# A change to a kernel

A Trainium2 kernel in raw Bass. Each change is traced through the code before it is run; then its result is given, and at the end why.

## The inputs

From the reference program:

~~~python
kernel_name = 'mk_vit_tower_cls_d2_tok_img1024_r4_108501'
~~~

The reference program's inputs, by name, type and shape:

~~~text
x: float32 [8, 1, 512, 256]
cls_tok: float32 [1, 1, 256]
L0_tok_w_qkv: float32 [768, 256]
L0_tok_b_qkv: float32 [768]
L0_tok_w_out: float32 [256, 256]
L0_tok_b_out: float32 [256]
L0_attn_W_alpha_w: float32 [256, 256]
L0_attn_W_alpha_b: float32 [256]
L0_attn_W_B_w: float32 [256, 256]
L0_attn_W_B_b: float32 [256]
L0_attn_W_C_w: float32 [256, 256]
L0_attn_W_C_b: float32 [256]
L0_attn_D_param: float32 [256]
L0_attn_ln_w: float32 [256]
L0_attn_ln_b: float32 [256]
L0_ffn_w1: float32 [1024, 256]
L0_ffn_conv_w: float32 [1024, 1, 3]
L0_ffn_conv_b: float32 [1024]
L0_ffn_w2: float32 [256, 1024]
L1_attn_W_in: float32 [1024, 256]
L1_attn_conv_w: float32 [512, 1, 4]
L1_attn_conv_b: float32 [512]
L1_attn_A_log: float32 [512, 16]
L1_attn_W_dt: float32 [512, 64]
L1_attn_b_dt: float32 [512]
L1_attn_W_B: float32 [16, 256]
L1_attn_W_C: float32 [16, 256]
L1_attn_W_out: float32 [256, 512]
L1_ffn_w_gate: float32 [1024, 256]
L1_ffn_w_up: float32 [1024, 256]
L1_ffn_w_down: float32 [256, 1024]
~~~

## The kernel

This version passes the check below. Parts that the changes do not touch are left out, as marked.

~~~python
from contextlib import ExitStack
import numpy as np
import concourse.bass as bass
from concourse import mybir
F32 = mybir.dt.float32
BF16 = mybir.dt.bfloat16
ALU = mybir.AluOpType
ACT = mybir.ActivationFunctionType
AX_X = mybir.AxisListType.X
RMAX = bass.bass_isa.ReduceOp.max
RADD = bass.bass_isa.ReduceOp.add
B, S, D = 8, 512, 256
T = S + 1
P = 128
KT = D // P
H, HD = 16, 16
HG = 4
NG = H // HG
QT = S // P
HID = 1024
HT = HID // P
DI, NS, DTR = 512, 16, 64
DT = DI // P
PAIR = 2
TURNS = B // PAIR
EPS = 1e-5
QMAX = 127.0
ROUND = 1.5 * 2.0 ** 23
SPLIT = T // 2 + 1
BANK = 512
ROWS_MAX = 6 * HD
KROWS = ROWS_MAX + 3
Q_PARTS = (0, 0, 1, 0, 1, 2)
K_PARTS = (0, 1, 0, 2, 1, 0)
VEC = {}
# ... lines 36 to 41 left out
NVEC = _n
SETUP_POOL = 6
SETUP_DVE = 5 + 5 + 2 + 15 + 1
Q_STEPS = (3, 3, 4, 5)
def plan_fills():
    order = []
    def each(*names):
        for p in range(PAIR):
            order.extend((n, p) for n in names)
    def ln(q):
        each(f"mean{q}")
        each(f"var{q}")
# ... lines 54 to 72 left out
FILLS = {}
for _i, _f in enumerate(plan_fills()):
    FILLS[_f] = (_i % 4, _i // 4)
NFILL = [sum(1 for s, _ in FILLS.values() if s == k) for k in range(4)]
NGRP = PAIR * NG
HEADS = PAIR * H
LAG_ST, LAG_PV = 6, 10
STEPS = HEADS + LAG_PV
O_STEP = LAG_PV + H + 2
def plan_units():
    u = []
    for s in range(STEPS):
        if s >= HG and s % HG == 0 and s <= HEADS:
            u.append(("M", s // HG - 1))
        if s < HEADS:
            u += [("S", s, t) for t in range(QT)]
        if s == O_STEP:
            u += [("O", 0, 0), ("O", 0, 1)]
    u += [("O", 1, 0), ("O", 1, 1)]
    return u
UNITS = {k: i for i, k in enumerate(plan_units())}
def build(nc, x, w, scratch, out):
    with ExitStack() as ctx:
        def sb(name, shape, dt=F32):
            return ctx.enter_context(nc.sbuf_tensor(name, shape, dt))
        sems = {}
        class Signal:
            def __init__(self, name, per):
                self.sem = ctx.enter_context(nc.semaphore(name))
                self.per, self.seen, self.name = per, 0, name
                sems[name] = self
            def by(self, ins, n=1):
                self.seen += n
                return ins.then_inc(self.sem, n)
            def wait(self, eng, k):
                assert 0 < k <= self.per, (self.name, k)
                eng.wait_ge(self.sem, k)
# ... lines 110 to 147 left out
        def big8(p, n):
            o = p * 2 * W8 + n * W8
            return big[:, o:o + W8].rearrange("p (c t) -> p c t", c=HT)
        def big_un(p):
            o = p * 2 * W8
            return big[:, o:o + KT * T].rearrange("p (c t) -> p c t", c=KT)
        def big_sq(p):
            o = p * 2 * W8 + KT * T
            return big[:, o:o + KT * T].rearrange("p (c t) -> p c t", c=KT)
        def big4(p, n):
            o = p * 2 * W8 + 2 * KT * T + n * DT * T
            return big[:, o:o + DT * T].rearrange("p (c t) -> p c t", c=DT)
        def mid2(p, n):
            o = p * 4 * DT * T + n * KT * T
            return mid[:, o:o + KT * T].rearrange("p (c t) -> p c t", c=KT)
        def mid1(p, n):
            o = p * 4 * DT * T + n * T
            return mid[:, o:o + T]
        def mid4(p, n):
            o = p * 4 * DT * T + n * DT * T
            return mid[:, o:o + DT * T].rearrange("p (c t) -> p c t", c=DT)
        def mid_bf(p, n, c):
            o = p * 4 * DT * T + n * KT * T
            return mid[:, o:o + c * T // 2 + c % 2].bitcast(BF16)[:, 0:c * T].rearrange("p (c t) -> p c t", c=c)
        W4 = DT * T
        def st(n, i):
            o = ((0, 2, 5)[n] + i % (2, 3, 2)[n]) * W4
            return big[:, o:o + W4].rearrange("p (c t) -> p c t", c=DT)
        def c_row(i):
            o = 7 * W4 + (i % 2) * T
            return big[:, o:o + T]
        psum = ctx.enter_context(nc.psum_tensor("psum", [P, 8 * BANK], F32))
        def slot(name, p, rows=P):
            s, _ = FILLS[name, p]
            o = s * 2 * BANK + BANK - SPLIT
            return psum[0:rows, o:o + T]
        def flat_slot(name, p):
            s, _ = FILLS[name, p]
            return psum[:, s * 2 * BANK:s * 2 * BANK + BANK]
        def unit(key):
            b = UNITS[key] % 3
            return psum[:, b * BANK:(b + 1) * BANK]
        def st_unit(v):
            o = (3 + 2 * (v % 2)) * BANK
            return psum[:, o:o + 2 * BANK].rearrange("p (k q) -> p k q", k=2)
        pv_bank = psum[:, 7 * BANK:8 * BANK]
        Y0 = 254
        y_psum = psum[:, Y0:Y0 + W4]
        Y_CUTS = [0] + [k * BANK - Y0 for k in range(1, 5)] + [W4]
        B0 = 6 * BANK - SPLIT
        b_psum = psum[:, B0:B0 + T]
        c_psum = psum[:, 7 * BANK:8 * BANK]
        turn_start = ctx.enter_context(nc.semaphore("turn_start"))
        pe_done, act_done, dve_done, pool_done = (
            ctx.enter_context(nc.semaphore(f"{n}_done")) for n in ("pe", "act", "dve", "pool"))
        weights_in = ctx.enter_context(nc.semaphore("weights_in"))
        raw_in = ctx.enter_context(nc.semaphore("raw_in"))
        setup_pool = ctx.enter_context(nc.semaphore("setup_pool"))
        setup_dve = ctx.enter_context(nc.semaphore("setup_dve"))
        setup_act = ctx.enter_context(nc.semaphore("setup_act"))
# ... lines 208 to 261 left out
        c_spread = Signal("c_spread", 2 * NS * PAIR)
        decay = Signal("decay", DT * NS * PAIR)
        c_copied = Signal("c_copied", 2 * NS * PAIR)
        b_used = Signal("b_used", NS * PAIR)
        scanned = Signal("scanned", NS * PAIR)
        hc_ready = Signal("hc_ready", NS * PAIR)
        y_summed = Signal("y_summed", NS * PAIR)
        gated = Signal("gated", PAIR)
        h3_ready = Signal("h3_ready", 2 * PAIR)
        g_deq = Signal("g_deq", HT * PAIR)
# ... lines 272 to 279 left out
        def col(name, k=0):
            return vec[:, VEC[name] + k:VEC[name] + k + 1]
        def chunks(name_ap):
            return ((0, SPLIT), (SPLIT, T))
        def q_of(q, p):
            return q * PAIR + p + 1
# ... lines 286 to 288 left out
        def q_step(q, p, n):
            return PAIR * sum(Q_STEPS[:q]) + p * Q_STEPS[q] + n
# ... lines 291 to 315 left out
        def wait_full(eng, name, p):
            s, n = FILLS[name, p]
            full[s].wait(eng, n + 1)
# ... lines 319 to 335 left out
                def store_parts(p):
                    qk_high.wait(sp, 4 * p + 4)
                    qk_rest.wait(sp, 3 * p + 3)
                    parts_stored[p].by(sp.dma_start(scratch[p].rearrange("c t p q -> p c t q"), parts), 16)
                def stack(p, t):
                    for dst, slots, t0 in ((q_stack, Q_PARTS, 0), (k_stack, K_PARTS, 2)):
                        for n, part in enumerate(slots):
                            stacked[p][t].by(sp.dma_start(
                                dst[HD * n:HD * n + HD, 8 * t:8 * t + 8, :],
                                scratch[p, part, t0 + t].rearrange("(h d) q -> d h q", d=HD)), 16)
                def stack_max(g):
                    unit_free.wait(sp, UNITS["M", g] + 1)
                    h0 = HG * (g % NG)
                    for c in range(3):
                        nm_stacked.by(sp.dma_start(q_stack[ROWS_MAX + c:ROWS_MAX + c + 1, h0:h0 + HG, :],
                                                   nm_rows[32 * c:32 * c + HG * QT, :]), 16)
# ... lines 352 to 372 left out
        def _(pe):
# ... lines 374 to 376 left out
            with pe.Fori(0, TURNS) as i:
                pe.wait_ge(turn_start, i + 1)
                pe.nop(nofuse=True)
                def slot_free(name, p):
                    s, n = FILLS[name, p]
                    if n:
                        sig, k = readers[in_slot[s, n - 1]]
                        sig.wait(pe, k)
                def fill(name, p, products, rows=P):
                    slot_free(name, p)
                    o = slot(name, p, rows)
                    for a, b in ((0, SPLIT), (SPLIT, T)):
                        for n, (lhs, rhs) in enumerate(products):
                            mm = nc.tensor.matmul(o[:, a:b], lhs, rhs[:, a:b], start=(n == 0),
                                                  stop=(n == len(products) - 1))
                    full[FILLS[name, p][0]].by(mm)
                def layer_norm(q, stream):
                    for p in range(PAIR):
                        if q == 1:
                            ln_normed.wait(pe, q_of(0, p))
                        elif q == 2:
                            h1_ready.wait(pe, 2 * p + 2)
                        elif q == 3:
                            h_ready.wait(pe, 2 * p + 2)
                        elif q == 4:
                            h3_ready.wait(pe, 2 * p + 2)
                        else:
                            cls_ready.wait(pe, p + 1)
                            unit_free.wait(pe, UNITS["O", p, 1] + 1)
                        fill(f"mean{q}", p, [(mean_w[:, :], stream(p)[:, k]) for k in range(KT)])
                    for p in range(PAIR):
                        ln_squared.wait(pe, q_of(q, p))
                        sq = big_sq(p) if q == 3 else mid2(p, 2)
                        fill(f"var{q}", p, [(mean_w[:, :], sq[:, k]) for k in range(KT)])
# ... lines 411 to 430 left out
                def unit_ready(key):
                    if UNITS[key] >= 3:
                        unit_free.wait(pe, UNITS[key] - 2)
                def scores(h):
                    if h % 8 == 0:
                        stacked[h // H][h % H // 8].wait(pe, 12 * 16)
                    for t in range(QT):
                        unit_ready(("S", h, t))
                        unit_full.by(nc.tensor.matmul(unit(("S", h, t)), q_stack[0:ROWS_MAX, h % H, t * P:(t + 1) * P],
                                                      k_stack[0:ROWS_MAX, h % H, :], start=True, stop=True))
                def shifted(h):
                    if h % HG == 0:
                        nm_stacked.wait(pe, 48 * (h // HG + 1))
                    for u in range(2):
                        v = 2 * h + u
                        if v >= 2:
                            probs_ready.wait(pe, v - 1)
                        for t in range(2):
                            k0 = (2 * u + t) * P
                            mm = nc.tensor.matmul(st_unit(v)[:, t], k_stack[0:KROWS, h % H, k0:k0 + P],
                                                  q_stack[0:KROWS, h % H, :], start=True, stop=True)
                        st_full.by(mm)
                def values(g, t):
                    if t == 0:
                        probs_ready.wait(pe, 2 * HG * (g + 1))
                        if g:
                            o_copied.wait(pe, g)
                    for j in range(HG):
                        mm = nc.tensor.matmul(pv_bank[32 * j:32 * j + 32, :], vaug[:, g // NG, t, HG * (g % NG) + j],
                                              probs[:, g % 2, j, t], start=(t == 0), stop=(t == QT - 1))
                    if t == QT - 1:
                        pv_done.by(mm)
                def project(p):
                    o_normed.wait(pe, NG * (p + 1))
                    for c in range(KT):
                        unit_ready(("O", p, c))
                        for g in range(NG):
                            mm = nc.tensor.matmul(unit(("O", p, c)), wo[:, g, c * P:(c + 1) * P], onorm[:, g],
                                                  start=(g == 0), stop=(g == NG - 1))
                        unit_full.by(mm)
                for s in range(STEPS):
                    if s >= HG and s % HG == 0 and s <= HEADS:
                        g = s // HG - 1
                        unit_ready(("M", g))
                        nm_done.wait(pe, 5 * (g + 1))
                        unit_full.by(nc.tensor.transpose(unit(("M", g))[0:96, 0:P // 2].bitcast(BF16), nm_parts[:, :],
                                                         identb[:, :]))
                    if s < HEADS:
                        scores(s)
                    if 0 <= s - LAG_ST < HEADS:
                        shifted(s - LAG_ST)
                    if s >= LAG_PV:
                        values((s - LAG_PV) // HG, (s - LAG_PV) % HG)
                    if s == O_STEP:
                        project(0)
                project(1)
                unit_free.wait(pe, len(UNITS))
                probs_ready.wait(pe, 2 * HG * NGRP)
                o_copied.wait(pe, NGRP)
                layer_norm(0, lambda p: hres[:, p])
                layer_norm(1, lambda p: mid2(p, 0))
                for p in range(PAIR):
                    affine.wait(pe, 2 * p + 2)
                    for name, wt in (("a", wa), ("u", wB)):
                        for c in range(KT):
                            fill(f"{name}{c}", p, [(wt[:, k, c * P:(c + 1) * P], mid2(p, 1)[:, k]) for k in range(KT)])
                for p in range(PAIR):
                    l0_scanned.wait(pe, p + 1)
                    for c in range(KT):
                        fill(f"c{c}", p, [(wC[:, k, c * P:(c + 1) * P], mid2(p, 5)[:, k]) for k in range(KT)])
                layer_norm(2, lambda p: hres[:, p])
                for p in range(PAIR):
                    q_ready.wait(pe, q_of(0, p))
                    for c in range(HT):
                        fill(f"f{c}", p, [(w1[:, k, c * P:(c + 1) * P], mid_bf(p, 1, 2)[:, k]) for k in range(KT)])
                for p in range(PAIR):
                    q_ready.wait(pe, q_of(1, p))
                    for c in range(KT):
                        fill(f"g{c}", p, [(w2[:, k, c * P:(c + 1) * P], mid_bf(p, 5, HT)[:, k]) for k in range(HT)])
                layer_norm(3, lambda p: hres[:, p])
                for p in range(PAIR):
                    ln_normed.wait(pe, q_of(3, p))
                    for c in range(DT):
                        fill(f"x{c}", p, [(wx[:, k, c * P:(c + 1) * P], big_un(p)[:, k]) for k in range(KT)])
                for p in range(PAIR):
                    for c in range(DT):
                        fill(f"z{c}", p, [(wz[:, k, c * P:(c + 1) * P], big_un(p)[:, k]) for k in range(KT)])
                for p in range(PAIR):
                    fill("bc", p, [(wbc[:, k], big_un(p)[:, k]) for k in range(KT)], rows=96)
                for p in range(PAIR):
                    for c in range(DT):
                        fill(f"d{c}", p, [(wdt[:, c * P:(c + 1) * P], big_un(p)[0:DTR, 0])])
                sp_pre.wait(pe, DT * PAIR)
                bc_split.wait(pe, 6 * PAIR)
                def spread_row(k, r, o0, a, b):
                    return nc.tensor.matmul(psum[:, o0:o0 + b - a], sel[:, r:r + 1].broadcast_to([96, P]),
                                            bcp[:, k // NS, a:b], start=True, stop=True)
                def spread_b(k):
                    if k:
                        b_used.wait(pe, k)
                    for a, b in ((0, SPLIT), (SPLIT, T)):
                        mm = spread_row(k, k % NS, B0 + a, a, b)
                    b_spread.by(mm)
                def spread_c(k, part):
                    if k or part:
                        c_copied.wait(pe, 2 * k + part)
                    a, b = ((0, SPLIT), (SPLIT, T))[part]
                    c_spread.by(spread_row(k, NS + k % NS, 7 * BANK, a, b))
                for k in range(2):
                    spread_b(k)
                    spread_c(k, 0)
                    spread_c(k, 1)
                for k in range(PAIR * NS):
                    n = k % NS
                    if k + 2 < PAIR * NS:
                        spread_b(k + 2)
                        spread_c(k + 2, 0)
                    hc_ready.wait(pe, k + 1)
                    if n == 0 and k:
                        gated.wait(pe, k // NS)
                    flat = st(2, n).rearrange("p c t -> p (c t)")
                    for m, (a, b) in enumerate(zip(Y_CUTS, Y_CUTS[1:])):
                        mm = nc.tensor.matmul(y_psum[:, a:b], ident[:, :], flat[:, a:b],
                                              start=(n == 0), stop=(n == NS - 1))
                        if m == 1 and k + 2 < PAIR * NS:
                            spread_c(k + 2, 1)
                    y_summed.by(mm)
                gated.wait(pe, PAIR)
                c_copied.wait(pe, 2 * NS * PAIR)
                b_used.wait(pe, NS * PAIR)
                for p in range(PAIR):
                    for c in range(KT):
                        fill(f"w{c}", p, [(wout[:, k, c * P:(c + 1) * P], mid4(p, 0)[:, k]) for k in range(DT)])
                layer_norm(4, lambda p: hres[:, p])
                for p in range(PAIR):
                    q_ready.wait(pe, q_of(2, p))
                    for c in range(HT):
                        for name, wt in (("G", wg), ("U", wu)):
                            fill(f"{name}{c}", p, [(wt[:, k, c * P:(c + 1) * P], mid_bf(p, 1, 2)[:, k]) for k in range(KT)])
                for p in range(PAIR):
                    q_ready.wait(pe, q_of(3, p))
                    for c in range(KT):
                        fill(f"y{c}", p, [(wd[:, k, c * P:(c + 1) * P], mid_bf(p, 5, HT)[:, k]) for k in range(HT)])
                for s in range(4):
                    full[s].wait(pe, NFILL[s])
                pe.drain().then_inc(pe_done, 1)
        @block.scalar
        def _(act):
            def run(o, a, func, **kw):
                return nc.scalar.activation(o, a, func, **kw)
            act.wait_ge(weights_in, 16 * n_plain)
            act.wait_ge(setup_dve, 1)
            run(aneg[:, :], vec[:, VEC["alog"]:VEC["alog"] + DT * NS], ACT.Exp).then_inc(setup_act, 1)
            act.wait_ge(setup_dve, SETUP_DVE)
            with act.Fori(0, TURNS) as i:
                act.wait_ge(turn_start, i + 1)
                act.nop(nofuse=True)
                def layer_norm(q):
                    for p in range(PAIR):
                        ln_centered.wait(act, q_of(q, p))
                        xc = big_un(p) if q == 3 else mid2(p, 1 if q == 1 else 0)
                        sq = big_sq(p) if q == 3 else mid2(p, 2)
                        ln_squared.by(run(sq, xc, ACT.Square))
                    for p in range(PAIR):
                        wait_full(act, f"var{q}", p)
                        ln_rstd.by(run(mid1(p, 14), slot(f"var{q}", p), ACT.Ln, bias=eps[:, 0:1]))
                    for p in range(PAIR):
                        ln_rstd.wait(act, 2 * PAIR * q + p + 1)
                        ln_rstd.by(run(mid1(p, 14), mid1(p, 14), ACT.Exp, scale=-0.5))
                for p in range(PAIR):
                    for c, name in enumerate(("q0", "q1", "k0", "k1")):
                        bias = col("bq" if c < 2 else "bk", c % 2)
                        wait_full(act, name, p)
                        qk_f32.by(run(qkf[:, p, c], flat_slot(name, p), ACT.Identity, bias=bias))
                        if c == 0 and p:
                            parts_stored[p - 1].wait(act, 16)
                        qk_high.by(run(parts[:, 0, c], flat_slot(name, p), ACT.Identity, bias=bias))
                qk_rest.wait(act, 3 * PAIR)
                full[FILLS["v1", PAIR - 1][0]].wait(act, FILLS["v1", PAIR - 1][1] + 1)
                for s in range(LAG_ST, STEPS + 2):
                    h = s - LAG_ST
                    if h < HEADS:
                        for u in range(2):
                            v = 2 * h + u
                            st_full.wait(act, v + 1)
                            if h >= 2 * HG and h % HG == 0 and u == 0:
                                pv_done.wait(act, h // HG - 1)
                            probs_ready.by(run(probs[:, h // HG % 2, h % HG, 2 * u:2 * u + 2], st_unit(v), ACT.Exp,
                                               scale=HD ** -0.5))
                    r, k = divmod(s - LAG_PV - HG, HG)
                    if r >= 0 and k == 0:
                        pv_done.wait(act, r + 1)
                        if r:
                            o_normed.wait(act, r)
                        o_copied.by(run(osb[:, :], pv_bank, ACT.Copy))
                    if r >= 0 and k == 1:
                        l_shuffled.wait(act, r + 1)
                        l_inverse.by(run(lsum[:, :], lsum[:, :], ACT.Ln))
                        l_inverse.wait(act, 2 * r + 1)
                        l_inverse.by(run(lsum[:, :], lsum[:, :], ACT.Exp, scale=-1.0))
                layer_norm(0)
                layer_norm(1)
                for p in range(PAIR):
                    ln_normed.wait(act, q_of(1, p))
                    for c in range(KT):
                        affine.by(run(mid2(p, 1)[:, c], mid2(p, 1)[:, c], ACT.Identity, bias=col("lnb", c),
                                      scale=col("lnw", c)))
                pads.wait(act, 4)
                for p in range(PAIR):
                    for c in range(KT):
                        wait_full(act, f"a{c}", p)
                        alpha_ready.by(run(mid2(p, 3)[:, c, 1:T], slot(f"a{c}", p)[:, 1:T], ACT.Sigmoid, bias=col("ba", c)))
                    for c in range(KT):
                        wait_full(act, f"u{c}", p)
                        u_ready.by(run(mid2(p, 4)[:, c], slot(f"u{c}", p), ACT.Identity, bias=col("bB", c)))
                layer_norm(2)
                for p in range(PAIR):
                    for c in range(HT + 2):
                        if c < HT:
                            f_deq.wait(act, HT * p + c + 1)
                            f_mid.by(run(big8(p, 1)[:, c], big8(p, 0)[:, c], ACT.Identity, bias=col("cb", c),
                                         scale=col("cw", 3 * c + 1)))
                        if c >= 2:
                            f_tap.wait(act, 2 * (HT * p + c - 2) + 2)
                            f_silu.by(run(big8(p, 1)[:, c - 2], big8(p, 1)[:, c - 2], ACT.Silu))
                layer_norm(3)
                for p in range(PAIR):
                    for c in range(DT):
                        wait_full(act, f"x{c}", p)
                        m_tap0.by(run(mid4(p, 0)[:, c], slot(f"x{c}", p), ACT.Identity, bias=col("mb", c),
                                      scale=col("mw", 4 * c + 3)))
                for p in range(PAIR):
                    for c in range(DT):
                        wait_full(act, f"z{c}", p)
                        z_silu.by(run(mid4(p, 1)[:, c], slot(f"z{c}", p), ACT.Silu))
                for p in range(PAIR):
                    for c in range(DT):
                        m_tap.wait(act, 3 * (DT * p + c) + 3)
                        m_silu.by(run(mid4(p, 0)[:, c], mid4(p, 0)[:, c], ACT.Silu))
                for p in range(PAIR):
                    for c in range(DT):
                        wait_full(act, f"d{c}", p)
                        sp_pre.by(run(mid4(p, 2)[:, c], slot(f"d{c}", p), ACT.Identity, bias=col("bdt", c)))
                for p in range(PAIR):
                    sp_pre.wait(act, DT * (p + 1))
                    sp_act.by(run(mid4(p, 3), mid4(p, 2), ACT.Abs))
                for p in range(PAIR):
                    sp_act.wait(act, p + 1)
                    sp_act.by(run(mid4(p, 3), mid4(p, 3), ACT.Exp, scale=-1.0))
                for p in range(PAIR):
                    sp_act.wait(act, PAIR + p + 1)
                    sp_act.by(run(big4(p, 0), mid4(p, 3), ACT.Ln, bias=1.0))
                dt_ready.wait(act, PAIR)
                bc_split.wait(act, 6 * PAIR)
                pads.wait(act, 6)
                for p in range(PAIR):
                    for n in range(NS):
                        k = NS * p + n
                        if k >= 2:
                            scanned.wait(act, k - 1)
                        for c in range(DT):
                            decay.by(run(st(0, n)[:, c, 1:T], mid4(p, 2)[:, c, 1:T], ACT.Exp,
                                         scale=aneg[:, c * NS + n:c * NS + n + 1]))
                        if k >= 2:
                            hc_ready.wait(act, k - 1)
                        for part, (a, b) in enumerate(((0, SPLIT), (SPLIT, T))):
                            c_spread.wait(act, 2 * k + part + 1)
                            c_copied.by(run(c_row(n)[:, a:b], c_psum[:, 0:b - a], ACT.Copy))
                layer_norm(4)
                for p in range(PAIR):
                    for c in range(HT):
                        g_deq.wait(act, HT * p + c + 1)
                        g_silu.by(run(big8(p, 0)[:, c], big8(p, 0)[:, c], ACT.Silu))
                g_silu.wait(act, HT * PAIR)
                act.drain().then_inc(act_done, 1)
        @block.vector
        def _(dve):
            V = nc.vector
            def affine2(o, a, s1, s2, op0, op1=ALU.bypass):
                return V.tensor_scalar(o, a, s1, s2, op0, op1)
            def over_channels(row, tiles=KT):
                return row.unsqueeze(1).broadcast_to([P, tiles, T])
            V.memset(eps[:, :], EPS).then_inc(setup_dve, 1)
            V.memset(mean_w[:, :], 1.0 / D).then_inc(setup_dve, 1)
            V.memset(nm_parts[:, :], 0.0).then_inc(setup_dve, 1)
            V.memset(wsum[:, :], 0.0).then_inc(setup_dve, 1)
            dve.wait_ge(setup_pool, 1)
            dve.wait_ge(setup_pool, SETUP_POOL)
            V.tensor_copy(identb[:, :], ident[:, :]).then_inc(setup_dve, 1)
            dve.wait_ge(raw_in, 16 * len(raw_w))
            raws = [big[:, n * raw_n:(n + 1) * raw_n] for n in range(len(raw_w))]
            done = 5
            dve.wait_ge(setup_dve, done)
            for n, raw in enumerate(raws):
                V.tensor_reduce(wsum[:, n:n + 1], raw, AX_X, ALU.add, apply_absolute_value=True).then_inc(setup_dve, 1)
                done += 1
            dve.wait_ge(setup_pool, SETUP_POOL + 1)
            affine2(wscale[:, :], wtot[:, :], 1.0 / (HID * D), 1e-5, ALU.mult, ALU.max).then_inc(setup_dve, 1)
            done += 1
            dve.wait_ge(setup_dve, done)
            V.reciprocal(winv[:, :], wscale[:, :]).then_inc(setup_dve, 1)
            done += 1
            dve.wait_ge(setup_dve, done)
            for n, raw in enumerate(raws):
                affine2(raw, raw, winv[:, n:n + 1], ROUND, ALU.mult, ALU.add).then_inc(setup_dve, 1)
            done += len(raws)
            dve.wait_ge(setup_dve, done)
            for raw in raws:
                affine2(raw, raw, ROUND, 1.0, ALU.subtract, ALU.min).then_inc(setup_dve, 1)
            done += len(raws)
            dve.wait_ge(setup_dve, done)
            for (t, _), raw in zip(raw_w, raws):
                affine2(t[:, :, :].rearrange("p k c -> p (k c)"), raw, -1.0, None, ALU.max).then_inc(setup_dve, 1)
            done += len(raws)
            dve.wait_ge(setup_act, 1)
            affine2(aneg[:, :], aneg[:, :], -1.0, None, ALU.mult).then_inc(setup_dve, 1)
            assert done + 1 == SETUP_DVE
            dve.wait_ge(weights_in, 16 * n_plain)
            dve.wait_ge(setup_dve, SETUP_DVE)
            with dve.Fori(0, TURNS) as i:
                dve.wait_ge(turn_start, i + 1)
                dve.nop(nofuse=True)
                def layer_norm(q, stream):
                    xc = [big_un(p) if q == 3 else mid2(p, 1 if q == 1 else 0) for p in range(PAIR)]
                    for p in range(PAIR):
                        wait_full(dve, f"mean{q}", p)
                        ln_centered.by(V.tensor_tensor(xc[p], stream(p), over_channels(slot(f"mean{q}", p)), ALU.subtract))
                    for p in range(PAIR):
                        ln_rstd.wait(dve, 2 * PAIR * q + PAIR + p + 1)
                        ln_normed.by(V.tensor_tensor(xc[p], xc[p], over_channels(mid1(p, 14)), ALU.mult))
                def absmax(q, p, a):
                    absmax_part.by(V.tensor_reduce(mid1(p, 6), a.rearrange("p c t -> p t c"), AX_X, ALU.max,
                                                   apply_absolute_value=True))
                def quantise(q, p, a, y, o, tiles):
                    absmax_all.wait(dve, q_of(q, p))
                    m, step, inv = mid1(p, 15), mid1(p, 7), mid1(p, 8)
                    n = 0
                    def next_step(ins):
                        nonlocal n
                        q_scale.by(ins)
                        n += 1
                        q_scale.wait(dve, q_step(q, p, n))
                    if q == 3:
                        next_step(V.tensor_tensor(m, m, mid1(p, 10), ALU.mult))
                    next_step(affine2(step, m, 1e-5, 1.0 / QMAX, ALU.max, ALU.mult))
                    next_step(V.reciprocal(inv, step))
                    if q == 3:
                        next_step(V.tensor_tensor(inv, inv, mid1(p, 10), ALU.mult))
                    if q == 2:
                        next_step(affine2(mid1(p, 9), step, wscale[:, 2:3], None, ALU.mult))
                        next_step(affine2(mid1(p, 10), step, wscale[:, 3:4], None, ALU.mult))
                    else:
                        k = {0: 0, 1: 1, 3: 4}[q]
                        next_step(affine2(mid1(p, 9), step, wscale[:, k:k + 1], None, ALU.mult))
                    assert n == Q_STEPS[q]
                    q_scaled.by(V.tensor_tensor(y, a, over_channels(inv, tiles), ALU.mult))
                    q_scaled.wait(dve, q_of(q, p))
                    q_ready.by(affine2(o, y, ROUND, ROUND, ALU.add, ALU.subtract))
                def add_ffn(f, name):
                    for p in range(PAIR):
                        for c in range(KT):
                            wait_full(dve, f"{name}{c}", p)
                            res_scaled.by(V.tensor_tensor(mid2(p, 2)[:, c], slot(f"{name}{c}", p), mid1(p, 9), ALU.mult))
                        for c in range(KT):
                            res_scaled.wait(dve, 2 * PAIR * f + 2 * p + c + 1)
                            h_ready.by(V.tensor_tensor(hres[:, p, c], hres[:, p, c], mid2(p, 2)[:, c], ALU.add))
# ... lines 797 to 812 left out
                def take_max(h):
                    for t in range(QT):
                        unit_full.wait(dve, UNITS["S", h, t] + 1)
                        k = h % HG * QT + t
                        if k == 0 and h:
                            nm_done.wait(dve, 5 * (h // HG))
                        unit_free.by(V.tensor_reduce(negmax[:, k:k + 1], unit(("S", h, t)), AX_X, ALU.max, negate=True))
# ... lines 820 to 834 left out
                for s in range(STEPS + 2):
                    if s >= HG and s % HG == 0 and s <= HEADS:
                        g = s // HG - 1
                        unit_full.wait(dve, UNITS["M", g] + 1)
# ... lines 839 to 845 left out
                    r, k = divmod(s - LAG_PV - HG, HG)
                    if r >= 0 and k == 0:
                        o_copied.wait(dve, r + 1)
                        l_shuffled.by(V.stream_shuffle(lsum[:, :], osb[:, :], mask=[16 + k % 16 for k in range(32)]))
# ... lines 850 to 856 left out
                for p in range(PAIR):
                    alpha_ready.wait(dve, 2 * p + 2)
                    u_ready.wait(dve, 2 * p + 2)
                    l0_scanned.by(V.tensor_tensor_scan(
                        mid2(p, 5).rearrange("p c t -> p (c t)"), mid2(p, 3).rearrange("p c t -> p (c t)"),
                        mid2(p, 4).rearrange("p c t -> p (c t)"), 0.0, ALU.mult, ALU.add))
                for p in range(PAIR):
                    for c in range(KT):
                        wait_full(dve, f"c{c}", p)
                        h1_part.by(V.scalar_tensor_tensor(out=hres[:, p, c], in0=slot(f"c{c}", p), scalar=col("bC", c),
                                                          in1=hres[:, p, c], op0=ALU.add, op1=ALU.add))
                    for c in range(KT):
                        h1_part.wait(dve, 2 * p + c + 1)
                        h1_ready.by(V.scalar_tensor_tensor(out=hres[:, p, c], in0=mid2(p, 0)[:, c], scalar=col("Dp", c),
                                                           in1=hres[:, p, c], op0=ALU.mult, op1=ALU.add))
                layer_norm(2, lambda p: hres[:, p])
                for p in range(PAIR):
                    ln_normed.wait(dve, q_of(2, p))
                    absmax(0, p, mid2(p, 0))
                for p in range(PAIR):
                    quantise(0, p, mid2(p, 0), mid2(p, 2), mid_bf(p, 1, 2), KT)
                for p in range(PAIR):
                    hd, acc = big8(p, 0), big8(p, 1)
                    def scale_back(c):
                        wait_full(dve, f"f{c}", p)
                        f_deq.by(V.tensor_tensor(hd[:, c], slot(f"f{c}", p), mid1(p, 9), ALU.mult))
                    scale_back(0)
                    scale_back(1)
                    for c in range(HT):
                        k = HT * p + c
                        f_mid.wait(dve, k + 1)
                        f_tap.by(V.scalar_tensor_tensor(out=acc[:, c, 1:T], in0=hd[:, c, 0:T - 1], scalar=col("cw", 3 * c),
                                                        in1=acc[:, c, 1:T], op0=ALU.mult, op1=ALU.add))
                        if c + 2 < HT:
                            scale_back(c + 2)
                        f_tap.wait(dve, 2 * k + 1)
                        f_tap.by(V.scalar_tensor_tensor(out=acc[:, c, 0:T - 1], in0=hd[:, c, 1:T], scalar=col("cw", 3 * c + 2),
                                                        in1=acc[:, c, 0:T - 1], op0=ALU.mult, op1=ALU.add))
                    if p:
                        f_silu.wait(dve, HT * p)
                        absmax(1, p - 1, big8(p - 1, 1))
                f_silu.wait(dve, HT * PAIR)
                absmax(1, PAIR - 1, big8(PAIR - 1, 1))
                for p in range(PAIR):
                    quantise(1, p, big8(p, 1), big8(p, 0), mid_bf(p, 5, HT), HT)
                add_ffn(0, "g")
                layer_norm(3, lambda p: hres[:, p])
                for p in range(PAIR):
                    for c in range(DT):
                        k = DT * p + c
                        m_tap0.wait(dve, k + 1)
                        xp, acc = slot(f"x{c}", p), mid4(p, 0)[:, c]
                        for n in range(1, 4):
                            if n > 1:
                                m_tap.wait(dve, 3 * k + n - 1)
                            m_tap.by(V.scalar_tensor_tensor(out=acc[:, n:T], in0=xp[:, 0:T - n], scalar=col("mw", 4 * c + 3 - n),
                                                            in1=acc[:, n:T], op0=ALU.mult, op1=ALU.add))
                for p in range(PAIR):
                    ps, dst = slot("bc", p, 96), bcp[:, p, 0:T]
                    r1, r2 = big_sq(p)[0:96, 0], big_sq(p)[0:96, 1]
                    wait_full(dve, "bc", p)
                    bc_split.by(V.tensor_copy(dst, ps))
                    bc_split.wait(dve, 6 * p + 1)
                    bc_split.by(V.tensor_tensor(r1, ps, dst, ALU.subtract))
                    bc_split.wait(dve, 6 * p + 2)
                    bc_split.by(V.tensor_copy(dst[32:64], r1[32:64]))
                    bc_split.by(V.tensor_copy(dst[64:96], r1[64:96]))
                    bc_split.wait(dve, 6 * p + 4)
                    bc_split.by(V.tensor_tensor(r2[64:96], r1[64:96], dst[64:96], ALU.subtract))
                    bc_split.wait(dve, 6 * p + 5)
                    bc_split.by(V.tensor_copy(dst[64:96], r2[64:96]))
                for p in range(PAIR):
                    e, u1 = mid4(p, 3), big4(p, 1)
                    sp_act.wait(dve, PAIR + p + 1)
                    sp_dve.by(affine2(u1, e, 1.0, 1.0, ALU.add, ALU.subtract))
                    sp_dve.wait(dve, 3 * p + 1)
                    sp_dve.by(V.tensor_tensor(u1, e, u1, ALU.subtract))
                    sp_act.wait(dve, 2 * PAIR + p + 1)
                    sp_dve.wait(dve, 3 * p + 2)
                    sp_dve.by(V.tensor_tensor(u1, big4(p, 0), u1, ALU.add))
                    sp_dve.wait(dve, 3 * p + 3)
                    dt_ready.by(V.scalar_tensor_tensor(out=mid4(p, 2).rearrange("p c t -> p (c t)"),
                                                       in0=mid4(p, 2).rearrange("p c t -> p (c t)"), scalar=0.0,
                                                       in1=u1.rearrange("p c t -> p (c t)"), op0=ALU.max, op1=ALU.add))
                dt_ready.wait(dve, PAIR)
                def spread(k):
                    b_spread.wait(dve, k + 1)
                    if k >= 3:
                        hc_ready.wait(dve, k - 2)
                    b_used.by(V.tensor_tensor(st(1, k), mid4(k // NS, 3), over_channels(b_psum, DT), ALU.mult))
                dtx_ready.wait(dve, PAIR)
                spread(0)
                for k in range(PAIR * NS):
                    if k + 1 < PAIR * NS:
                        spread(k + 1)
                    decay.wait(dve, DT * (k + 1))
                    b_used.wait(dve, k + 1)
                    flat = st(1, k).rearrange("p c t -> p (c t)")
                    scanned.by(V.tensor_tensor_scan(flat, st(0, k).rearrange("p c t -> p (c t)"), flat, 0.0,
                                                    ALU.mult, ALU.add))
                    if k and k % NS == 0 or k == PAIR * NS - 1:
                        p = (k - 1) // NS
                        y_summed.wait(dve, NS * (p + 1))
                        gated.by(V.tensor_tensor(mid4(p, 0), y_psum.rearrange("p (c t) -> p c t", c=DT), mid4(p, 1),
                                                 ALU.mult))
                for p in range(PAIR):
                    for c in range(KT):
                        wait_full(dve, f"w{c}", p)
                        h3_ready.by(V.tensor_tensor(hres[:, p, c], hres[:, p, c], slot(f"w{c}", p), ALU.add))
                layer_norm(4, lambda p: hres[:, p])
                for p in range(PAIR):
                    ln_normed.wait(dve, q_of(4, p))
                    absmax(2, p, mid2(p, 0))
                for p in range(PAIR):
                    quantise(2, p, mid2(p, 0), mid2(p, 2), mid_bf(p, 1, 2), KT)
                for p in range(PAIR):
                    for c in range(HT + 1):
                        if c < HT:
                            wait_full(dve, f"G{c}", p)
                            g_deq.by(V.tensor_tensor(big8(p, 0)[:, c], slot(f"G{c}", p), mid1(p, 9), ALU.mult))
                        if c:
                            wait_full(dve, f"U{c - 1}", p)
                            g_silu.wait(dve, HT * p + c)
                            prod.by(V.tensor_tensor(big8(p, 1)[:, c - 1], slot(f"U{c - 1}", p), big8(p, 0)[:, c - 1], ALU.mult))
                    prod.wait(dve, HT * (p + 1))
                    absmax(3, p, big8(p, 1))
                for p in range(PAIR):
                    quantise(3, p, big8(p, 1), big8(p, 0), mid_bf(p, 5, HT), HT)
                add_ffn(1, "y")
                h_ready.wait(dve, 4 * PAIR)
                dve.drain().then_inc(dve_done, 1)
        @block.gpsimd
        def _(pool):
            G = nc.gpsimd
            G.memset(ident[:, :], 0.0).then_inc(setup_pool, 1)
            G.memset(sel[:, :], 0.0).then_inc(setup_pool, 1)
            pool.wait_ge(setup_pool, 2)
            G.affine_select(out=ident[:, :], in_=ident[:, :], compare_op=ALU.not_equal, fill=1.0, base=0,
                            pattern=[[-1, P]], channel_multiplier=1).then_inc(setup_pool, 1)
            for c in range(3):
                pool.wait_ge(setup_pool, 3 + c)
                G.affine_select(out=sel[:, :], in_=sel[:, :], compare_op=ALU.not_equal, fill=1.0, base=-32 * c,
                                pattern=[[-1, 32]], channel_multiplier=1).then_inc(setup_pool, 1)
            pool.wait_ge(setup_dve, 10)
            G.partition_all_reduce(wtot[:, :], wsum[:, :], P, RADD).then_inc(setup_pool, 1)
            pool.wait_ge(setup_dve, SETUP_DVE)
            with pool.Fori(0, TURNS) as i:
                pool.wait_ge(turn_start, i + 1)
                pool.nop(nofuse=True)
                def reduce_absmax(q):
                    for p in range(PAIR):
                        absmax_part.wait(pool, q_of(q, p))
                        absmax_all.by(G.partition_all_reduce(mid1(p, 15), mid1(p, 6), P, RMAX))
                pads.by(G.memset(k_stack[ROWS_MAX:KROWS, :, :], 1.0))
                pads.wait(pool, 1)
                pads.by(G.memset(vaug[:, :, :, :, HD:32].rearrange("p b k h e -> p (b k h) e"), 1.0))
                for g in range(NGRP):
                    l_inverse.wait(pool, 2 * g + 2)
                    if g == NG:
                        unit_full.wait(pool, UNITS["O", 0, 1] + 1)
                    o_normed.by(G.tensor_tensor(onorm[:, g % NG], osb[:, :], lsum[:, :], ALU.mult))
                for p in range(PAIR):
                    if p == 0:
                        pv_done.wait(pool, NGRP)
                    pads.by(G.memset(mid2(p, 3)[:, :, 0:1], 0.0))
                reduce_absmax(0)
                reduce_absmax(1)
                for p in range(PAIR):
                    dt_ready.wait(pool, p + 1)
                    m_silu.wait(pool, DT * (p + 1))
                    dtx_ready.by(G.tensor_tensor(mid4(p, 3), mid4(p, 2), mid4(p, 0), ALU.mult))
                    if p == PAIR - 1:
                        for k in range(2):
                            pads.by(G.memset(st(0, k)[:, :, 0:1], 0.0))
                for p in range(PAIR):
                    for n in range(NS):
                        k = NS * p + n
                        scanned.wait(pool, k + 1)
                        c_copied.wait(pool, 2 * k + 2)
                        if k >= 2:
                            y_summed.wait(pool, k - 1)
                        hc_ready.by(G.tensor_tensor(st(2, k), st(1, k), c_row(k).unsqueeze(1).broadcast_to([P, DT, T]), ALU.mult))
                reduce_absmax(2)
                reduce_absmax(3)
                absmax_all.wait(pool, n_q)
                pool.drain().then_inc(pool_done, 1)
        for sig in sems.values():
            assert sig.seen == sig.per, (sig.name, sig.seen, sig.per)
_WEIGHTS = ["w1", "w2", "wg", "wu", "wd", "wq", "wk", "wv", "wo", "wa", "wB", "wC", "wx", "wz", "wbc", "wout", "wdt",
            "vec", "bv"]
def kernel(**inputs):
    import numpy as _np
# ... lines 1049 to 1084 left out
    x = nc.dram_tensor("in_x", (B, KT, P, S), F32, kind="ExternalInput").ap()
    w = {}
    for name in _WEIGHTS:
        arrays[f"in_{name}"] = _np.ascontiguousarray(ws[name])
        w[name] = nc.dram_tensor(f"in_{name}", ws[name].shape, F32, kind="ExternalInput").ap()
    scratch = nc.dram_tensor("scratch", (PAIR, 3, 4, P, S), BF16, kind="Internal").ap()
    out = nc.dram_tensor("out_0", (B, KT, P, T), F32, kind="ExternalOutput").ap()
# ... lines 1092 to 1096 left out
~~~

## The check

Each version is built for the chip and then run in the instruction-level simulator with its race detector on. The run must end, and the outputs must be finite and agree with the reference within bounds. A version can fail by a data race, a semaphore race, a deadlock, NaN or inf, wrong values, a read of memory that it has not written, or a refusal by the build. The simulator fills memory that was never written with NaN and refuses most reads of bytes that still belong to an earlier tile.

## Change 1, to the kernel above

~~~diff
--- before.py
+++ after.py
@@ -540,20 +540,23 @@
                     spread_b(k)
                     spread_c(k, 0)
                     spread_c(k, 1)
+                spread_b(2)
+                spread_b(3)
                 for k in range(PAIR * NS):
                     n = k % NS
                     if k + 2 < PAIR * NS:
-                        spread_b(k + 2)
                         spread_c(k + 2, 0)
                     hc_ready.wait(pe, k + 1)
                     if n == 0 and k:
                         gated.wait(pe, k // NS)
-                    flat = st(2, n).rearrange("p c t -> p (c t)")
+                    flat = st(2, k).rearrange("p c t -> p (c t)")
                     for m, (a, b) in enumerate(zip(Y_CUTS, Y_CUTS[1:])):
                         mm = nc.tensor.matmul(y_psum[:, a:b], ident[:, :], flat[:, a:b],
                                               start=(n == 0), stop=(n == NS - 1))
                         if m == 1 and k + 2 < PAIR * NS:
                             spread_c(k + 2, 1)
+                        if m == 2 and k + 4 < PAIR * NS:
+                            spread_b(k + 4)
                     y_summed.by(mm)
                 gated.wait(pe, PAIR)
                 c_copied.wait(pe, 2 * NS * PAIR)
@@ -689,13 +692,13 @@
                         if k >= 2:
                             scanned.wait(act, k - 1)
                         for c in range(DT):
-                            decay.by(run(st(0, n)[:, c, 1:T], mid4(p, 2)[:, c, 1:T], ACT.Exp,
+                            decay.by(run(st(0, k)[:, c, 1:T], mid4(p, 2)[:, c, 1:T], ACT.Exp,
                                          scale=aneg[:, c * NS + n:c * NS + n + 1]))
                         if k >= 2:
                             hc_ready.wait(act, k - 1)
                         for part, (a, b) in enumerate(((0, SPLIT), (SPLIT, T))):
                             c_spread.wait(act, 2 * k + part + 1)
-                            c_copied.by(run(c_row(n)[:, a:b], c_psum[:, 0:b - a], ACT.Copy))
+                            c_copied.by(run(c_row(k)[:, a:b], c_psum[:, 0:b - a], ACT.Copy))
                 layer_norm(4)
                 for p in range(PAIR):
                     for c in range(HT):
@@ -944,21 +947,23 @@
                     if k >= 3:
                         hc_ready.wait(dve, k - 2)
                     b_used.by(V.tensor_tensor(st(1, k), mid4(k // NS, 3), over_channels(b_psum, DT), ALU.mult))
+                def gate(p):
+                    y_summed.wait(dve, NS * (p + 1))
+                    gated.by(V.tensor_tensor(mid4(p, 0), y_psum.rearrange("p (c t) -> p c t", c=DT), mid4(p, 1),
+                                             ALU.mult))
                 dtx_ready.wait(dve, PAIR)
                 spread(0)
                 for k in range(PAIR * NS):
                     if k + 1 < PAIR * NS:
                         spread(k + 1)
+                    if k % NS == 1 and k > NS:
+                        gate(k // NS - 1)
                     decay.wait(dve, DT * (k + 1))
                     b_used.wait(dve, k + 1)
                     flat = st(1, k).rearrange("p c t -> p (c t)")
                     scanned.by(V.tensor_tensor_scan(flat, st(0, k).rearrange("p c t -> p (c t)"), flat, 0.0,
                                                     ALU.mult, ALU.add))
-                    if k and k % NS == 0 or k == PAIR * NS - 1:
-                        p = (k - 1) // NS
-                        y_summed.wait(dve, NS * (p + 1))
-                        gated.by(V.tensor_tensor(mid4(p, 0), y_psum.rearrange("p (c t) -> p c t", c=DT), mid4(p, 1),
-                                                 ALU.mult))
+                gate(PAIR - 1)
                 for p in range(PAIR):
                     for c in range(KT):
                         wait_full(dve, f"w{c}", p)
~~~

### Trace

1. The diff, in its order.
 - PE prologue: `spread_b(2)` and `spread_b(3)` are added, which write `b_psum`, wait on `b_used` and raise `b_spread`.
 - PE loop: `spread_b(k + 2)` is removed from the top of the trip. `spread_b(k + 4)` is added after product m == 2 of the y sum. `st(2, n)` becomes `st(2, k)`.
 - ACT: `st(0, n)` becomes `st(0, k)`, and `c_row(n)` becomes `c_row(k)`.
 - DVE: the gating product becomes `gate(p)`. Gate 0 moves from after scan 16 to trip 17, between `spread(18)` and scan 17. Gate 1 runs after the loop. It touches `y_psum`, `mid4(p, 0)`, `mid4(p, 1)`, `y_summed` and `gated`.

2. Index renames. `st` takes `i % (2, 3, 2)[n]`, so planes 0 and 2 are taken modulo 2, and `c_row` uses `i % 2`. With k = 16p + n and 16 even, k and n have the same parity. For k = 17, n = 1, both select slot 1. The addresses are identical. The decay's scale column still uses n in `aneg[:, c * NS + n...]`, which is correct because the state number repeats per image.

3. PSUM placement. `B0` = 3072 − 257 = 2815, so `b_psum` covers columns 2815..3327, which is the end of bank 5 and the start of bank 6. `y_psum` covers 254..2305, banks 0 to 4. `c_psum` is bank 7. `Y_CUTS` is 0, 258, 770, 1282, 1794, 2052, giving five products, so m == 2 exists in every trip. Does a `start=True` product of `spread_b` inserted between y products break the accumulation? The Trainium skill says such a matmul clears the written bits only in its own 2 KiB bank; banks 5 and 6 hold no part of y. The two pieces of b split at 3072, so neither product crosses a bank. `mm` inside `spread_b` is a local name, and `y_summed.by(mm)` still attaches to product m == 4.

4. Counts. `spread_b` runs for 0, 1 in the loop, 2, 3 in the prologue, then k + 4 for k = 0..27, that is 4..31. That is 32, once each and ascending, so `b_spread` k + 1 still names row k. `gated` gets two increments: `k % NS == 1 and k > NS` is true only at k = 17, with `k // NS - 1` = 0, and `gate(PAIR - 1)` adds the second. Both totals are unchanged.

5. Does PE overwrite `b_psum` before DVE reads it? `spread_b(j)` waits `b_used` ≥ j. DVE's `spread(j - 1)` is the j-th increment and reads `b_psum` in that instruction, so bank access by PE comes after the read completes. In the other direction `spread(j)` waits `b_spread` j + 1, attached to the second piece; by the skill page on the TensorE, matmuls complete in program order, so the first piece has landed too. Ordered both ways for j = 2, 3, 19 and 31.

6. Does the prologue hang? PE reaches `spread_b(2)` after `spread_c(1, 1)`, which waits `c_copied` 3, from ACT index 1 part 0. ACT indices 0 and 1 wait on neither `scanned` nor `hc_ready`. `spread_b(2)` needs `b_used` 2, from `spread(1)` in DVE trip 0, with `b_spread` 2 already issued. `spread_b(3)` needs `b_used` 3, from `spread(2)` in DVE trip 1, after scan 0. Scan 0 needs decay 4 and `b_used` 1; `spread(2)` needs `b_spread` 3 and, with k < 3, no `hc_ready`. All of that arrives without a y product.

7. First loop trips. In trip 0, `spread_c(2, 0)` waits `c_copied` 4, from ACT index 1, which needs `c_spread` 4, already issued. `hc_ready` 1 needs scan 0 and `c_copied` 2. At m == 1, `spread_c(2, 1)` waits `c_copied` 5; ACT index 2 needs `scanned` 1, `hc_ready` 1 and `c_spread` 5, all available. At m == 2, `spread_b(4)` waits `b_used` 4, from `spread(3)` in DVE trip 2: `b_spread` 4 is out, and `hc_ready` 1 is met. Scan 1 before it needs decay 8, from ACT index 1.

8. Middle trip, general k. `spread_b(k + 4)` needs `spread(k + 3)`, in DVE trip k + 2, which needs `hc_ready` k + 1. PE has already passed `hc_ready.wait(pe, k + 1)` in this trip. Scan k + 1 needs decay of index k + 1; ACT gets there after copying index k, whose `c_spread` 2k + 2 was issued in PE trip k − 2. No dependency points at the unfinished y sum of trip k.

9. Does the moved gate close a cycle with this lookahead? Trip 15 of PE must finish before `y_summed` reaches 16, and within it m == 2 runs `spread_b(19)`, waiting `b_used` 19. That increment is `spread(18)`. DVE trip 17 executes `spread(k + 1)`, namely 18, and only afterwards `gate(0)`, which waits `y_summed` 16. So `spread(18)` is ahead of the blocking wait. It needs `b_spread` 19, from PE trip 14, and `hc_ready` 16, pool index 15, which needs scan 15, `c_copied` 32 and `y_summed` 14. Scan 16 precedes it in DVE trip 16 and needs decay 68, from ACT index 16 with `scanned` 15. All are reachable.

10. After that, PE trip 16 passes `spread_c(18, 0)` in bank 7, waits `hc_ready` 17 (scan 16 is before the gate), then `gated.wait(pe, 1)`. Gate 0 reads banks 0 to 4 after `y_summed` 16; PE's next write there is after `gated` 1. No bank overlap arises. At m == 2 of trip 16, `spread_b(20)` needs `spread(19)` in DVE trip 18, after scan 17, with ACT index 17 free of the gate. That closes too.

11. Slot reuse with the gate later. `spread(18)` writes `st(1, 18)`, slot 0, last read by pool index 15; `hc_ready` 16 covers it. Pool index 16 writes `st(2, 0)` after `y_summed` 15, and index 17 after 16. ACT's decay into `st(0, 17)` waits `scanned` 16. `gate(0)` writes `mid4(0, 0)`, whose pool reader `dtx_ready` was awaited before the loop; `spread` uses only `mid4(·, 3)`.

12. The end. Trips 28 to 31 issue no `spread_b`. DVE finishes scan 31 before `gate(1)`; that lets `hc_ready` 32 and `y_summed` 32 arrive, then `gated` 2. The `w` fills wait `gated` 2, `c_copied` 64 and `b_used` 32 before reusing the banks. The parts left out (`kernel`, `plan_fills`, `split_max`) are not altered by the diff.

13. Weighing. No fault was met in ordering, banks, counts or addresses. The riskiest new access is `spread_b(19)` inside trip 15, against the gate's wait on that trip; it is closed by `spread(k + 1)` standing before `gate(k // NS - 1)` on the DVE queue. The forecast is a pass.

Verdict before the run: it passes the check (chance of passing: 92 in 100).

### Result

The version passed the check.

## Why change 1 passed

A near version deadlocked:

~~~text
DeadlockException: Deadlock detected!
simulate(): machine quiescent with 26 timeline(s) still parked — deadlock:
  core 0 I-1566: parked on SemWait { wait: SyncWait { sync_type: semaphore, id: 174, ant_name: Some("b_used"), wait_mode: sem_ge_imm, wait_value: Some(19), wait_reg: None }, receive_overhead_ns: 29 }
  core 0 I-2689: parked on SemWait { wait: SyncWait { sync_type: semaphore, id: 171, ant_name: Some("c_spread"), wait_mode: sem_ge_imm, wait_value: Some(37), wait_reg: None }, receive_overhead_ns: 8 }
[cut]
~~~

From that version to this one:

~~~diff
--- before.py
+++ after.py
@@ -948,4 +948,8 @@
                         hc_ready.wait(dve, k - 2)
                     b_used.by(V.tensor_tensor(st(1, k), mid4(k // NS, 3), over_channels(b_psum, DT), ALU.mult))
+                def gate(p):
+                    y_summed.wait(dve, NS * (p + 1))
+                    gated.by(V.tensor_tensor(mid4(p, 0), y_psum.rearrange("p (c t) -> p c t", c=DT), mid4(p, 1),
+                                             ALU.mult))
                 dtx_ready.wait(dve, PAIR)
                 spread(0)
@@ -953,4 +957,6 @@
                     if k + 1 < PAIR * NS:
                         spread(k + 1)
+                    if k % NS == 1 and k > NS:
+                        gate(k // NS - 1)
                     decay.wait(dve, DT * (k + 1))
                     b_used.wait(dve, k + 1)
@@ -958,9 +964,5 @@
                     scanned.by(V.tensor_tensor_scan(flat, st(0, k).rearrange("p c t -> p (c t)"), flat, 0.0,
                                                     ALU.mult, ALU.add))
-                    if k and k % NS == 0 or k == PAIR * NS - 1:
-                        p = (k - 1) // NS
-                        y_summed.wait(dve, NS * (p + 1))
-                        gated.by(V.tensor_tensor(mid4(p, 0), y_psum.rearrange("p (c t) -> p c t", c=DT), mid4(p, 1),
-                                                 ALU.mult))
+                gate(PAIR - 1)
                 for p in range(PAIR):
                     for c in range(KT):
~~~

The place most easily broken is the change of image. In PE trip 15, product m == 2 runs `spread_b(19)`, whose `b_used.wait(pe, k)` asks for 19. That increment is `spread(18)`, made in DVE trip 17. PE signals `y_summed` 16 only after the last product of trip 15.

In the passing version trip 17 runs `spread(k + 1)` before `gate(k // NS - 1)`, so `b_used` reaches 19 before DVE blocks on `y_summed` 16. PE then finishes trip 15 and the gate goes through.

The near version kept the gating product after scan 16, in trip 16. DVE waited there for `y_summed` 16 with only 18 increments of `b_used` made, while PE waited for the 19th: a two-engine cycle. I-1566, parked on `b_used` 19, is likely that PE wait. I-2689, on `c_spread` 37, is likely ACT index 18, part 0; `spread_c(18, 0)` belongs to PE trip 16, never reached. The message names no engines, and no wait on `y_summed` is among its printed lines.

The kernel before the change was safe with the old gate because trip 15 ran `spread_b(17)`, needing only `spread(16)`, from DVE trip 15. The deciding rule comes from the code's queue order and wait values; the message confirms it.

The trace in hindsight. The forecast was right. Step 9 decided it: `spread_b(19)` in trip 15 waits for `b_used` 19, and `spread(18)` stands ahead of the gate's wait in DVE trip 17. The near version's parked wait on 19 shows that this ordering is the one that matters. Step 12 sets aside the left-out parts, which the diff does not alter, and the finding does not rest on them. The result settles, for the simulator, the doubts about the prologue, slot reuse and the last gate; a chip was not run.

To carry over. When a producer's lookahead is lengthened, recompute at each image boundary which consumer trip makes the awaited increment, and check that the increment comes before any wait in that consumer for the producer's unfinished trip.
